# A change to a kernel

A Trainium2 kernel in raw Bass. Each change is traced through the code before it is run; then its result is given, and at the end why.

## The inputs

From the reference program:

~~~python
kernel_name = 'mk_gnn_ffn_d1_gnn_r8_2a9615'
~~~

The reference program's inputs, by name, type and shape:

~~~text
x: float32 [1250, 1024]
src: int32 [20000]
dst: int32 [20000]
edge_type_8: int32 [20000]
L0_gnn_weight: float32 [8, 1024, 1024]
L0_gnn_root: float32 [1024, 1024]
L0_gnn_bias: float32 [1024]
L0_gnn_w_gate: float32 [2048, 1024]
L0_gnn_b_gate: float32 [1024]
L0_ffn_weight: float32 [1024, 1024]
L0_ffn_gamma: float32 [1024]
L0_ffn_beta: float32 [1024]
~~~

## The kernel

This version passes the check below. Parts that the changes do not touch are left out, as marked.

~~~python
import contextlib
from contextlib import ExitStack
import concourse.bass as bass
from concourse import mybir
F32, F32R = mybir.dt.float32, mybir.dt.float32r
F16, BF16, I32 = mybir.dt.float16, mybir.dt.bfloat16, mybir.dt.int32
ALU = mybir.AluOpType
ACT = mybir.ActivationFunctionType
AX = mybir.AxisListType
P = 128
N, D, R, E = 1250, 1024, 8, 20000
TP = 125
NT = N // TP
KT = D // P
H = 512
NH = D // H
EC = E // TP
PAIRS = (E + NT * (2 * P - 1)) // (2 * P)
CH = 2 * PAIRS
AHEAD = 4
GS = 2 * AHEAD
CHX = CH + GS
STG = 4
NB = 5
LN_EPS = 1e-5
MAGIC = 1.5 * 2.0 ** 23
assert PAIRS % AHEAD == 0 and EC % NB == 0
def build(nc, x, src, dst, etype, wall, bias, bgate, wffn, gamma, beta, out):
    ctx = ExitStack()
    with ctx:
        def sb(name, shape, dt):
            return ctx.enter_context(nc.sbuf_tensor(name, shape, dt))
        def sem(name):
            return ctx.enter_context(nc.semaphore(name))
        y_dram = [nc.dram_tensor(f"y_dram{j}", [R * N, H], F32, kind="Internal").ap() for j in range(NH)]
        rz_dram = nc.dram_tensor("rz_dram", [2 * NH * N, H], F32, kind="Internal").ap()
        agg_dram = nc.dram_tensor("agg_dram", [N, H], F32, kind="Internal").ap()
        inv_dram = nc.dram_tensor("inv_dram", [P * NT * R, 1], F32, kind="Internal").ap()
        tern_dram = nc.dram_tensor("tern_dram", [KT * P, D], BF16, kind="Internal").ap()
        y2_dram = nc.dram_tensor("y2_dram", [N, D], F32, kind="Internal").ap()
        xn_dram = nc.dram_tensor("xn_dram", [N, D], F32, kind="Internal").ap()
# ... lines 42 to 47 left out
        gath = sb("gath", [P, 6, H], F32)
# ... lines 49 to 61 left out
        mv = sb("mv", [P, NT, 2], F32)
        stats = sb("stats", [P, 2, 6], F32)
        sm = sb("sm", [P, 64], F32)
        amax = sb("amax", [P, NT], F32)
        def bank(name):
            return ctx.enter_context(nc.psum_tensor(name, [P, H], F32))
# ... lines 68 to 71 left out
        fb = yb + ab
        gb = [yb, ab]
        mb = ab + [perm_b, cnt_b]
        MB = len(mb)
        big = agg[:, :, :].rearrange("p t c -> p (t c)")
        gbig = gath[:, :, :].rearrange("p s c -> p (s c)")
        T = [big[:, i * D:(i + 1) * D] for i in range(5)]
        G = [gbig[:, i * D:(i + 1) * D] for i in range(3)]
        EV = evict[:, :, :].rearrange("p s c -> p (s c)")
# ... lines 81 to 86 left out
        xl_ready = sem("xl_ready")
        tr_ready = sem("tr_ready")
        tr_hi = sem("tr_hi")
        tr_lo = sem("tr_lo")
# ... lines 91 to 105 left out
        w_hi_done = sem("w_hi_done")
        w_lo_done = sem("w_lo_done")
        y_ready = sem("y_ready")
        y_free = sem("y_free")
        y_stored = [sem("y_stored0"), sem("y_stored1")]
        oh_ready = sem("oh_ready")
        oh_used = sem("oh_used")
        eq_ready = sem("eq_ready")
        idx_ready = sem("idx_ready")
        s_inv = sem("s_inv")
        scratch_free = sem("scratch_free")
        agg_set = sem("agg_set")
        agg_out = sem("agg_out")
        icopy = sem("icopy")
        icopy_seen = sem("icopy_seen")
        g_landed = [sem(f"g_landed{i}") for i in range(GS)]
        gw_landed = [sem(f"gw_landed{i}") for i in range(GS)]
        msg_hi_done = sem("msg_hi_done")
        msg_lo_done = sem("msg_lo_done")
        agg_mm = sem("agg_mm")
        agg_added = sem("agg_added")
        root_added = sem("root_added")
        ul_in = sem("ul_in")
        ur_out = sem("ur_out")
        w_kept = sem("w_kept")
        u_summed = sem("u_summed")
        a_in = [sem("a_in0"), sem("a_in1")]
        x_in = [sem("x_in0"), sem("x_in1")]
        z_in = [sem("z_in0"), sem("z_in1")]
        y2_out = [sem("y2_out0"), sem("y2_out1")]
        xn_out = [sem("xn_out0"), sem("xn_out1")]
        s_nm = sem("s_nm")
        th_done = sem("th_done")
        xl2_ready = sem("xl2_ready")
        base_ready = sem("base_ready")
        s_bc = sem("s_bc")
        gate_ready = [sem("gate_ready0"), sem("gate_ready1")]
        gate_taken = sem("gate_taken")
        y2_ready = sem("y2_ready")
        n_ready = sem("n_ready")
        xn_ready = sem("xn_ready")
# ... lines 147 to 170 left out
        OHW = NB * (P + 2 * CH + CH + TP + 3 + NT * R)
        def batch_slot(s):
            at, res = s * OHW, []
            for w in (P, 2 * CH, CH, TP + 3, NT * R):
                res.append(big16[:, at:at + NB * w].rearrange("p (c w) -> p c w", c=NB))
                at += NB * w
            return res
# ... lines 178 to 181 left out
        WS = w_stage[:, :, :].rearrange("p s c -> p (s c)")
        A = [G[0], G[1]]
        Xx = [G[2], T[0]]
        Rr = [T[1], T[2]]
        Zz = [T[3], T[4]]
        Xn = [WS[:, 0:D], WS[:, D:2 * D]]
        Xe = [Xn[0], Xn[1], Xx[0]]
        Ze = [Zz[0], Zz[1], Xx[1]]
        E_ORDER = [NT - 2, NT - 1] + list(range(NT - 2))
        exb, evb = extra[:, :].bitcast(BF16), EV.bitcast(BF16)
        Qb = [exb[:, 0:D], exb[:, D:2 * D], exb[:, 2 * D:3 * D]]
        qT = [q[:, 0:KT * TP].rearrange("p (k n) -> p k n", k=KT) for q in (exb[:, 3 * D:4 * D], evb[:, 0:D])]
        XA = T + G + [X0, X1]
        TR_BEFORE = [(0, 1), (2,), (3, 4), (5, 6, 7), (8, 9)] + [()] * 5
        LN_GROUPS = ((0, 3), (3, NT))
# ... lines 197 to 206 left out
        rows = lambda ap, t: ap[t * TP:(t + 1) * TP, :]
        rz_v = rz_dram.rearrange("(u n) c -> n u c", u=2 * NH)
        f = lambda ap: ap.bitcast(F32)
        pairs_b1 = [0] + [2 if m % 4 == 3 and m < 32 else 1 for m in range(1, 4 * NT - 3)] + [0] * 3
        pairs_c1 = [0] * 2 + [2, 3] * (NT - 1)
        pairs_c2 = [3, 2] * (NT - 2) + [3] + [0] * 3
        assert 2 * sum(pairs_b1) == PAIRS and sum(pairs_c1) + sum(pairs_c2) == PAIRS
        LOOPS = (
# ... lines 215 to 219 left out
        ROOT_R = 17
        def stored(u):
            return (u - 1 if isinstance(u, int) and u > ROOT_R else u) * NT
        def loop(eng, iters):
            return eng.Fori(0, iters) if iters > 1 else contextlib.nullcontext(0)
        def sorts(n, s, m):
            return n == 2 and s * NT + m < EC // NB // 2
        block = ctx.enter_context(nc.Block())
        def with_pairs(n, s, m):
            pairs = LOOPS[n][3]
            if pairs is None:
                return []
            at = sum(pairs[:s * NT + m])
            return range(at, at + pairs[s * NT + m])
        def before(n):
            return sum(lp[1] * sum(lp[3]) for lp in LOOPS[:n] if lp[3] and lp[4] == LOOPS[n][4])
        def lo_half(dve, n0, t):
            for h in range(2):
                dve.wait_ge(tr_hi, n0 + h + 1)
                dst3 = (xt_lo[:, 4 * h:4 * h + 4, t * TP:(t + 1) * TP])
                hi3 = f(xt_hi[:, 4 * h:4 * h + 4, t * TP:(t + 1) * TP])
                dve.tensor_tensor(dst3, tb[h][:, 0:4 * TP].rearrange("p (k n) -> p k n", k=4), hi3,
                                  ALU.subtract).then_inc(tr_lo, 1)
        @block.sync
        def _(sp):
            def load_w(g, k):
                sp.dma_start(w_stage[:, k % STG, :], wall[g * P:(g + 1) * P, :]).then_inc(w_landed[k % STG], 16)
# ... lines 247 to 250 left out
            for t in range(3, NT):
                sp.dma_start(XA[t][0:TP, :], rows(x, t)).then_inc(s_x[t], 16)
                if t < 3 + KT - STG:
                    k = t - 3 + STG
                    sp.wait_ge(w_lo_done, k - STG + 1)
                    load_w(k, k)
            for n, (first, iters, units, _, half) in enumerate(LOOPS):
                table, t0 = ((y_dram[0], 0), (y_dram[1], 8), (rz_dram, 16))[0 if first < 8 else 1 if first < 16 else 2]
                with loop(sp, iters) as i:
                    for s in range(units):
                        u = i * units + (first + s)
                        for m in range(NT):
                            if m < KT:
                                sp.wait_ge(w_lo_done, u * KT + (KT + m - STG + 1))
                                sp.dma_start(w_stage[:, m % STG, :], wall[bass.ds(u * (KT * P) + (KT + m) * P, P), :]
                                             ).then_inc(w_landed[m % STG], 16)
# ... lines 267 to 276 left out
                                for t in range(2):
                                    sp.dma_start(U_left[t][0:TP, :], rz_dram[t * TP:(t + 1) * TP, :]).then_inc(ul_in, 16)
                            if (n, s, m) == (5, 1, 8):
                                sp.wait_ge(agg_added, 2 * PAIRS + MB)
                                sp.dma_start(rz_dram[N:2 * N, :].rearrange("(t p) c -> p t c", p=TP), agg[0:TP, :, :]
                                             ).then_inc(ur_out, 16)
                            if n == 1 and s == 1 and m < KT:
                                sp.wait_ge(tern_c, m + 1)
                                sp.dma_start(tern_dram[m * P:(m + 1) * P, :], tern_out[m % 2]
                                             ).then_inc(tern_st[m % 2], 16)
            for k in range(KT):
                sp.wait_ge(w_lo_done, 21 * KT + k - STG + 1)
                load_w(21 * KT + k, k)
            def load_u(t):
                sp.dma_start(A[t % 2][0:TP, :].rearrange("p (u c) -> p u c", u=2), rz_v[t * TP:(t + 1) * TP, 0:2, :]
                             ).then_inc(a_in[t % 2], 16)
            sp.wait_ge(ur_out, 16)
            for t in range(NT + 2):
                s = t % 2
                if t < NT:
                    if t >= 2:
                        sp.wait_ge(base_ready, t - 1)
                        load_u(t)
                        sp.wait_ge(y2_ready, t - 1)
                    elif t == 1:
                        sp.wait_ge(th_done, 2)
                        sp.wait_ge(tr_ready, 2 * NT + 4)
                    sp.dma_start(Xx[s][0:TP, :], rows(x, t)).then_inc(x_in[s], 16)
                if 2 <= t < NT:
                    sp.wait_ge(y2_ready, t - 1)
                    sp.dma_start(rows(y2_dram, t - 2), Zz[s][0:TP, :]).then_inc(y2_out[s], 16)
                    sp.wait_ge(y2_out[s], 16 * (t // 2))
                    sp.wait_ge(n_ready, t - 1)
                if t < NT:
                    sp.dma_start(Zz[s][0:TP, :].rearrange("p (u c) -> p u c", u=2), rz_v[t * TP:(t + 1) * TP, 2:4, :]
                                 ).then_inc(z_in[s], 16)
                if 2 <= t < NT:
                    sp.wait_ge(xn_ready, t - 1)
                    sp.dma_start(rows(xn_dram, t - 2), Xn[s][0:TP, :]).then_inc(xn_out[s], 16)
            def load_y(v):
                if v >= 3:
                    sp.wait_ge(o_out[v % 3], 16 * (v // 3))
                sp.dma_start(Ze[v % 3][0:TP, :], rows(y2_dram, E_ORDER[v])).then_inc(ze_in[v % 3], 16)
            ternary = tern_dram.rearrange("(o p) c -> p o c", p=P)
            sp.wait_ge(base_ready, NT)
            sp.wait_ge(xl2_ready, NT)
            sp.dma_start(tern_w[1].rearrange("p o k c -> p o (k c)"), ternary[:, 4:8, :]).then_inc(s_tern, 16)
            sp.wait_ge(y2_ready, NT)
            for q in range(2):
                sp.wait_ge(y2_out[q], 16 * (NT // 2 - 1))
                sp.wait_ge(xn_out[q], 16 * (NT // 2 - 1))
            sp.dma_start(Xe[2][0:TP, :], rows(xn_dram, E_ORDER[2])).then_inc(xe_in[2], 16)
            sp.dma_start(tern_w[0].rearrange("p o k c -> p o (k c)"), ternary[:, 0:4, :]).then_inc(s_tern, 16)
            load_y(2)
            for v in range(NT):
                sp.wait_ge(f_done, 2 * (v + 1))
                sp.dma_start(rows(out, E_ORDER[v]), Ze[v % 3][0:TP, :]).then_inc(o_out[v % 3], 16)
                if v + 3 < NT:
                    load_y(v + 3)
            for q in range(3):
                sp.wait_ge(o_out[q], 16 * ((NT + 2 - q) // 3))
        @block.tensor
        def _(pe):
            def transpose_tile(src_tile, n0):
                for h in range(2):
                    if n0 + h >= 2:
                        pe.wait_ge(tr_lo, n0 + h - 1)
                    for q in range(4):
                        ins = pe.transpose(tb[h][:, q * TP:(q + 1) * TP],
                                           src_tile[0:TP, (4 * h + q) * P:(4 * h + q + 1) * P], ident[0:TP, 0:TP])
                    ins.then_inc(tr_ready, 1)
            def transpose_u(t):
                for h, part in enumerate((U_left[t][0:TP, :], agg[0:TP, t, :])):
                    pe.wait_ge(tr_lo, 2 * NT + 2 * t + h - 1)
                    for q in range(4):
                        ins = pe.transpose(tb[h][:, q * TP:(q + 1) * TP], part[:, q * P:(q + 1) * P], ident[0:TP, 0:TP])
                    ins.then_inc(tr_ready, 1)
            def ranks():
                w2 = 2 * EC
                pe.wait_ge(s_const, 7)
                pe.wait_ge(oh_tile, 1)
                for q in range(NT // 2):
                    for n, tri, m in ((2 * q, ones_b, P), (2 * q + 1, low_tri, TP)):
                        if n >= 2:
                            pe.wait_ge(rank_used, n - 1)
                        pe.matmul(ab[n % 2][0:m, 0:w2], tri[:, 0:m], oh_t[:, q * w2:(q + 1) * w2], start=True, stop=True
                                  ).then_inc(rank_ready, 1)
            def chunk(c, e, pair, b):
                pe.wait_ge(msg_lo_done, c + 1)
                if e == 0:
                    pe.wait_ge(agg_added, pair + 1)
                pe.matmul(mb[b][0:TP, :], onehot[:, e, 0:TP], msg_hi[:, e, :], start=e == 0, stop=False)
                pe.matmul(mb[b][0:TP, :], onehot[:, e, 0:TP], msg_lo[:, e, :], start=False, stop=e == 1
                          ).then_inc(agg_mm, 1)
            def sort_batch(b, s):
                ohl, rhs, _, ohlow, oh80 = batches[s]
                pe.wait_ge(oh_ready, b + 1)
                for c in range(NB):
                    end = c == NB - 1
                    pe.matmul(perm_b[:, 0:2 * CH], ohl[:, c, :], rhs[:, c, :], start=False, stop=end, skip_group_check=True)
                    ins = pe.matmul(cnt_b[0:TP, 0:NT * R], ohlow[:, c, 0:TP], oh80[:, c, :], start=False, stop=end,
                                    skip_group_check=True)
                ins.then_inc(oh_used, 1)
            def products(bank_j, s, k, m):
                xh, xl = xt_hi[:, k, m * TP:(m + 1) * TP], xt_lo[:, k, m * TP:(m + 1) * TP]
                o = bank_j[0:TP, :]
                pe.matmul(o, xh, w_hi[:, s, k, :], start=k == 0, stop=False)
                pe.matmul(o, xh, w_lo[:, s, k, :], start=False, stop=False)
                return pe.matmul(o, xl, w_hi[:, s, k, :], start=False, stop=k == KT - 1)
            pe.wait_ge(s_const, 5)
            for n, (first, iters, units, pairs, half) in enumerate(LOOPS):
                with loop(pe, iters) as i:
                    for s in range(units):
                        for m in range(NT):
                            u = i * units + (first + s)
                            if n == 0 and s == 0:
                                for t in TR_BEFORE[m]:
                                    pe.wait_ge(xl_ready, t + 1)
                                    transpose_tile(XA[t], 2 * t)
                                pe.wait_ge(tr_lo, 2 * (m + 1))
                            todo = [(i * (2 * sum(pairs)) + (2 * (before(n) + p) + e + half * CH), e,
                                     i * sum(pairs) + (before(n) + p + half * PAIRS), (before(n) + p) % MB)
                                    for p in with_pairs(n, s, m) for e in range(2)]
                            if (n, s) == (4, 1) and m >= 2:
                                pe.wait_ge(root_added, m - 1)
                            elif (n, s) == (5, 0) and m < 2:
                                pe.wait_ge(root_added, NT - 1 + m)
                            else:
                                pe.wait_ge(y_free, stored(u) + (m + 1))
                            gaps = {}
                            for q in range(len(todo)):
                                gaps.setdefault(KT - 1 - (len(todo) - 1 - q) * 6 // len(todo), []).append(todo[q])
                            for k in range(KT):
                                if m == 0:
                                    pe.wait_ge(w_lo_done, u * KT + (k + 1))
                                ins = products(yb[m % 2], s % 2, k, m)
                                if k == KT - 1:
                                    ins.then_inc(y_ready, 1)
                                for c in gaps.get(k, []):
                                    chunk(*c)
                            if n == 0 and (s, m) == (0, NT - 1):
                                ranks()
                            if n == 1 and s == 1 and m < KT:
                                pe.wait_ge(tern_ready, m + 1)
                                if m >= 2:
                                    pe.wait_ge(tern_c, m - 1)
                                tbb = tb[m % 2][:, :].bitcast(BF16)
                                for k in range(KT):
                                    ins = pe.transpose(tbb[:, k * P:(k + 1) * P], tern_v[m][:, k * P:(k + 1) * P], ident_b[:, :])
# ... lines 426 to 429 left out
                                pe.matmul(cnt_b[0:TP, 0:NT * R], z[:, 0:TP], z[:, 0:NT * R], start=True, stop=True)
                            if sorts(n, s, m):
                                sort_batch(i * (EC // NB // 2) + (s * NT + m), m % 2)
                            if (n, s) == (5, 1) and m in (7, 8):
                                pe.wait_ge(ul_in, 32)
                                pe.wait_ge(agg_added, 2 * PAIRS + MB)
                                transpose_u(m - 7)
            def gate(t, j):
                pe.wait_ge(tr_lo, 2 * NT + 2 * (t + 1))
                if t >= 2:
                    pe.wait_ge(gate_taken, 2 * (t - 2) + j + 1)
                for k in range(KT):
                    if t == 0:
                        pe.wait_ge(w_lo_done, (20 + j) * KT + k + 1)
                    ins = products(gb[t % 2][j], j, k, t)
                ins.then_inc(gate_ready[j], 1)
            def transpose_a(t):
                pe.wait_ge(a_in[t % 2], 16 * (t // 2))
                transpose_tile(A[t % 2], 2 * NT + 2 * t)
            pe.wait_ge(y_free, stored(20) + 2)
            for t, j in ((0, 0), (1, 0), (0, 1), (1, 1)):
                gate(t, j)
            transpose_a(2)
            for t in range(2, NT):
                if t + 1 < NT:
                    transpose_a(t + 1)
                gate(t, 0)
                gate(t, 1)
            def transpose_q(t):
                pe.wait_ge(q_ready, t + 1)
                if t >= 2:
                    pe.wait_ge(qt_done, t - 1)
                else:
                    pe.wait_ge(tr_lo, 4 * NT)
                tbb = tb[t % 2][:, :].bitcast(BF16)
                for k in range(KT):
                    ins = pe.transpose(tbb[:, k * P:k * P + TP], Qb[t % 3][0:TP, k * P:(k + 1) * P], ident_b[0:TP, 0:TP])
                ins.then_inc(qt_ready, 1)
            transpose_q(0)
            transpose_q(1)
            pe.wait_ge(s_tern, 32)
            for t in range(NT):
                pe.wait_ge(qt_done, t + 1)
                for j in range(NH):
# ... lines 474 to 483 left out
        def _(act):
            def tr_half(n, t, h):
                act.wait_ge(tr_ready, n + 1)
                act.activation(xt_hi[:, 4 * h:4 * h + 4, t * TP:(t + 1) * TP],
                               tb[h][:, 0:4 * TP].rearrange("p (k n) -> p k n", k=4), ACT.Copy).then_inc(tr_hi, 1)
            def w_split_hi(landed, s, k):
                act.wait_ge(w_landed[k % STG], landed)
                act.activation(w_hi[:, s, k, :], w_stage[:, k % STG, :], ACT.Copy).then_inc(w_hi_done, 1)
# ... lines 492 to 494 left out
            def sqrt_group(g):
                t0, t1 = LN_GROUPS[g]
                act.wait_ge(sd_ready, g + 1)
                act.activation(mv[0:TP, t0:t1, 1], mv[0:TP, t0:t1, 1], ACT.Sqrt).then_inc(sd_done, 1)
# ... lines 499 to 501 left out
            for n, (first, iters, units, pairs, half) in enumerate(LOOPS):
                with loop(act, iters) as i:
                    for s in range(units):
                        u = i * units + (first + s)
                        for m in range(NT):
                            if n == 0 and s == 0 and m < NT // 2:
                                for t in TR_BEFORE[m]:
                                    for h in range(2):
                                        tr_half(2 * t + h, t, h)
                                if m == 0:
                                    sqrt_group(1)
# ... lines 513 to 517 left out
                            for p in with_pairs(n, s, m):
                                q = before(n) + p
                                for e in range(2):
# ... lines 521 to 523 left out
                                    if half == 0:
                                        act.wait_ge(gw_landed[s6], landed)
                                        scale = w_slot[:, s6, :]
                                    else:
                                        scale = w_all[:, bass.ds(i * (2 * sum(pairs)) + (2 * q + e), 1)]
                                    act.wait_ge(agg_mm, i * (2 * sum(pairs)) + (2 * q + e + half * CH + 1))
# ... lines 530 to 533 left out
                                    act.wait_ge(y_stored[m % 2], stored(u) * 8 + 16 * (m // 2))
                                act.activation(evict[0:TP, m % 2, :], yb[m % 2][0:TP, :], ACT.Copy).then_inc(y_free, 1)
                            if (n, s) == (5, 1) and m in (7, 8):
                                for h in range(2):
                                    tr_half(2 * NT + 2 * (m - 7) + h, m - 7, h)
                            if n == 1 and s == 1 and m < KT:
                                act.wait_ge(tern_t, m + 1)
                                if m >= 2:
                                    act.wait_ge(tern_st[m % 2], 16 * (m // 2))
                                act.activation(tern_out[m % 2], tb[m % 2][:, :].bitcast(BF16), ACT.Copy
                                               ).then_inc(tern_c, 1)
            act.wait_ge(y_ready, 20 * NT)
            for k in range(KT):
                w_split_hi(16 * (21 * 2 + k // STG + 1), 1, k)
            def tanh(t):
                s = t % 2
                if t >= 2:
                    act.wait_ge(y2_ready, t - 1)
                    act.activation(Rr[s][0:TP, :], A[s][0:TP, :], ACT.Tanh).then_inc(th_done, 1)
                else:
                    act.wait_ge(ur_out, 16)
                    for h, part in enumerate((U_left[t][0:TP, :], agg[0:TP, t, :])):
                        ins = act.activation(Rr[s][0:TP, h * H:(h + 1) * H], part, ACT.Tanh)
                    ins.then_inc(th_done, 1)
                act.wait_ge(th_done, t + 1)
                act.wait_ge(x_in[s], 16 * (t // 2 + 1))
                act.wait_ge(s_nm, 1)
                act.activation(A[s][0:TP, :], Xx[s][0:TP, :], ACT.Identity, bias=nmean[0:TP, t:t + 1],
                               scale=mv[0:TP, t, 1:2]).then_inc(xl2_ready, 1)
            for t in range(2):
                tanh(t)
            for t in range(NT):
                if t + 2 < NT:
                    for h in range(2):
                        tr_half(2 * NT + 2 * (t + 2) + h, t + 2, h)
                act.wait_ge(sd_ready, t + 3)
                act.activation(sm[0:TP, 0:1], sm[0:TP, 0:1], ACT.Sqrt).then_inc(sd_done, 1)
                if t + 2 < NT:
                    tanh(t + 2)
            for t in range(NT):
                act.wait_ge(qt_ready, t + 1)
                if t >= 2:
                    act.wait_ge(f_ready, 2 * (t - 1))
                act.activation(qT[t % 2], tb[t % 2][:, :].bitcast(BF16).rearrange("p (k n) -> p k n", k=KT)[:, :, 0:TP],
                               ACT.Copy).then_inc(qt_done, 1)
                if t + 3 < NT:
                    act.wait_ge(q_ready, t + 1)
                    act.dma_start(Xe[t % 3][0:TP, :], rows(xn_dram, E_ORDER[t + 3])).then_inc(xe_in[t % 3], 16)
        @block.vector
        def _(dve):
            steps = [0]
            def done(ins):
                steps[0] += 1
                ins.then_inc(s_dve, 1)
                dve.wait_ge(s_dve, steps[0])
            dve.sem_inc(agg_added, MB)
            def row_stats(tile, mean_var, wait=True):
                for h in range(2):
                    done(dve.bn_stats(stats[0:TP, h, :], tile[:, h * H:(h + 1) * H]))
                done(dve.bn_aggr(mean_var, stats[0:TP, 0:2, :].rearrange("p a b -> p (a b)")))
            def normalise(t):
                dve.tensor_scalar(XA[t][0:TP, :], XA[t][0:TP, :], mv[0:TP, t, 0:1], mv[0:TP, t, 1:2], ALU.subtract, ALU.mult
                                  ).then_inc(xl_ready, 1)
            for g, (t0, t1) in enumerate(LN_GROUPS):
                for t in range(t0, t1):
                    dve.wait_ge(s_x[t], 16)
                    row_stats(XA[t][0:TP, :], mv[0:TP, t, :])
                dve.tensor_scalar(mv[0:TP, t0:t1, 1], mv[0:TP, t0:t1, 1], LN_EPS, None, ALU.add).then_inc(sd_ready, 1)
                dve.wait_ge(sd_done, g + 1)
# ... lines 603 to 605 left out
                if g == 0:
                    for t in range(2):
                        lo_half(dve, 2 * t, t)
            for t in range(2, NT):
                lo_half(dve, 2 * t, t)
            dve.wait_ge(s_edges, 48)
            done(dve.tensor_copy(srcf, ei[0]))
# ... lines 613 to 618 left out
            tl = cur
            done(dve.scalar_tensor_tensor(lowf, tl, -float(TP), dstf, ALU.mult, ALU.add))
            for t in range(NT):
                ins = dve.tensor_scalar(oh_t[:, t * EC:(t + 1) * EC], tl, float(t), None, ALU.is_equal)
            ins.then_inc(oh_tile, 1)
            done(dve.tensor_copy(typf, ex[11].bitcast(I32)))
            done(dve.scalar_tensor_tensor(k80, tl, float(R), typf, ALU.mult, ALU.add))
            done(dve.scalar_tensor_tensor(bfld, typf, float(P), lowf, ALU.mult, ALU.add))
            done(dve.tensor_scalar(bfld, bfld, 1.0, None, ALU.add))
            for o in range(KT):
# ... lines 629 to 656 left out
            o3 = oh_t.rearrange("p (t c) -> p t c", t=NT)
            done(dve.tensor_tensor(v3, v3, delta_t[0:TP, :].unsqueeze(2).to_broadcast([TP, NT, EC]), ALU.add))
            done(dve.tensor_tensor(rankV, rankV, oh_t, ALU.mult))
            done(dve.tensor_reduce(pcf, rankV.rearrange("p (t c) -> p c t", t=NT), AX.X, ALU.add))
            pos_i, lane_i = tile_a.bitcast(I32), tile_b.bitcast(I32)
# ... lines 662 to 667 left out
            i128 = cumT[:, 2 * CHX:2 * CHX + CH]
            done(dve.tensor_scalar(i128, iota[:, :], float(P), None, ALU.mult))
            done(dve.memset(ca, float(NT - 1)))
            done(dve.memset(cb, float(NT - 1)))
# ... lines 672 to 675 left out
            done(dve.tensor_copy(tile_i[0:1, :], ca[0:1, :].rearrange("o (c e) -> o c e", e=2)[:, :, 0]))
            dve.tensor_scalar(low_s[:, :], ca, float(R), None, ALU.mult).then_inc(scratch_free, 1)
            dve.wait_ge(part_out, 1)
            done(dve.tensor_scalar(thr, psums[:, 0:1], 1.0 / (D * D), None, ALU.mult))
            done(dve.tensor_scalar(thr, thr, 0.7, None, ALU.mult))
            done(dve.tensor_scalar(nthr, thr, -1.0, None, ALU.mult))
            for o in range(KT):
                dve.wait_ge(s_wf[o % 2], 16 * (KT // 2 + o // 2 + 1))
# ... lines 684 to 686 left out
                dve.wait_ge(tern_ready, o + 1)
                done(dve.scalar_tensor_tensor(G2b, w, 1.0, tern_v[o], ALU.mult, ALU.mult, accum_out=asum[:, o:o + 1]))
                dve.scalar_tensor_tensor(G2b, tern_v[o], 1.0, tern_v[o], ALU.mult, ALU.mult,
                                         accum_out=asum[:, KT + o:KT + o + 1]).then_inc(wf_used, 1)
                dve.wait_ge(wf_used, KT + o + 1)
# ... lines 692 to 696 left out
            def bc(ap, w):
                return ap.unsqueeze(2).to_broadcast([TP, NB, w])
            def io(w):
                return iota[0:TP, 0:w].unsqueeze(1).to_broadcast([TP, NB, w])
            with dve.Fori(0, 2) as i:
                for b20 in range(EC // NB // 2):
# ... lines 703 to 710 left out
                    dve.wait_ge(eq_ready, b + 1)
                    dve.tensor_tensor(rhs[:, :, 0:CH], eq, bc(cols(srcf), CH), ALU.mult)
                    dve.tensor_tensor(rhs[:, :, CH:2 * CH], eq, bc(cols(bfld), CH), ALU.mult).then_inc(oh_ready, 1)
            dve.wait_ge(oh_used, EC // NB + 2)
            sv = big[:, 0:4 * CH].rearrange("p (a c) -> p a c", a=4)
# ... lines 716 to 728 left out
            done(dve.tensor_scalar(sv[:, 0, :], sv[:, 0, :], 0.0, None, ALU.max))
            done(dve.scalar_tensor_tensor(idx_all[:, 0, 0:CH], sv[:, 0, :], float(N), perm_b[:, 0:CH], ALU.mult, ALU.add))
            done(dve.scalar_tensor_tensor(sv[:, 1, :], low, float(NT * R), sv[:, 0, :], ALU.mult, ALU.add))
            done(dve.tensor_tensor(idx_all[:, 1, 0:CH], sv[:, 1, :], low_s[:, 0:CH], ALU.add))
            dve.tensor_copy(low_s[:, 0:CH], low).then_inc(idx_ready, 1)
            def split(c, at, half):
                e, s6, n = at % 2, at % GS, c + half * CH
                factor = w_slot[:, s6, :] if half == 0 else w_all[:, bass.ds(c, 1)]
                dve.wait_ge(agg_mm, n + 1)
                dve.tensor_scalar(onehot[:, e, 0:TP], iota[:, 0:TP], low_s[:, bass.ds(c, 1)], None, ALU.is_equal)
                dve.wait_ge(msg_hi_done, n + 1)
                dve.scalar_tensor_tensor(msg_lo[:, e, :], gslot[s6], factor, f(msg_hi[:, e, :]),
                                         ALU.mult, ALU.subtract).then_inc(msg_lo_done, 1)
                if half == 0:
                    dve.tensor_copy(w_all[:, bass.ds(c, 1)], w_slot[:, s6, :]).then_inc(w_kept, 1)
            def add(p, at, half):
                v = dve.value_load(tile_i[0:1, bass.ds(p, 1)], min_val=0, max_val=NT - 1)
                dve.wait_ge(agg_mm, 2 * p + (2 * half * PAIRS + 4))
                dve.wait_ge(agg_added, p + (half * PAIRS + MB))
                acc = agg[0:TP, bass.ds(v, 1), :]
                dve.tensor_tensor(acc, acc, mb[at % MB][0:TP, :].unsqueeze(1), ALU.add).then_inc(agg_added, 1)
            def edges(first, last, half):
                def step(p, at):
                    for e in range(2):
                        split(2 * p + (2 + e), 2 * at + 2 + e, half)
                    add(p, at, half)
                n = (last - first - (last == PAIRS)) // AHEAD
                if n > 1:
                    with dve.Fori(0, n) as i:
                        for j in range(AHEAD):
                            step(i * AHEAD + (first + j), first + j)
                    first += n * AHEAD
                for p in range(first, last):
                    if p + 1 < PAIRS:
                        step(p, p)
                    else:
                        add(p, p, half)
            dve.wait_ge(idx_ready, 2)
            for half in range(NH):
                split(0, 0, half)
                split(1, 1, half)
                dve.wait_ge(agg_set, 16 * (half + 1))
                if half == 0:
                    edges(0, PAIRS, 0)
                    continue
                at = sum(pairs_c1[:NT])
                edges(0, at, 1)
                for m in range(NT):
                    edges(at, at + pairs_c1[NT + m], 1)
                    at += pairs_c1[NT + m]
                    dve.wait_ge(y_ready, ROOT_R * NT + m + 1)
                    dve.wait_ge(agg_added, PAIRS + at + MB)
                    dve.tensor_tensor(agg[0:TP, m, :], yb[m % 2][0:TP, :], agg[0:TP, m, :], ALU.add).then_inc(root_added, 1)
                    dve.wait_ge(root_added, m + 1)
                edges(at, PAIRS, 1)
            done(dve.tensor_tensor(nmean[0:TP, :], mv[0:TP, :, 0], mv[0:TP, :, 1], ALU.mult))
            dve.tensor_scalar(nmean[0:TP, :], nmean[0:TP, :], -1.0, None, ALU.mult).then_inc(s_nm, 1)
            for t in range(2):
                lo_half(dve, 2 * NT + 2 * t, t)
            mvt = sm[0:TP, 2:4]
            for t in range(NT):
                s = t % 2
                r, xx, z, xn = (b[s][0:TP, :] for b in (Rr, Xx, Zz, Xn))
                dve.wait_ge(base_ready, t + 1)
                for j in range(NH):
                    dve.wait_ge(gate_ready[j], t + 1)
                    dve.tensor_tensor(z[:, j * H:(j + 1) * H], gb[t % 2][j][0:TP, :], z[:, j * H:(j + 1) * H], ALU.add
                                      ).then_inc(gate_taken, 1)
                dve.wait_ge(gate_taken, 2 * t + 2)
                done(dve.tensor_tensor(z, z, r, ALU.mult))
                dve.tensor_tensor(z, z, xx, ALU.add).then_inc(y2_ready, 1)
                dve.wait_ge(y2_ready, t + 1)
                row_stats(z, mvt)
                done(dve.tensor_scalar(sm[0:TP, 1:2], mvt[:, 1:2], LN_EPS, LN_EPS, ALU.add, ALU.mult))
                dve.tensor_tensor(sm[0:TP, 0:1], sm[0:TP, 1:2], mvt[:, 1:2], ALU.add).then_inc(sd_ready, 1)
                if t >= 2:
                    dve.wait_ge(xn_out[s], 16 * (t // 2))
                else:
                    dve.wait_ge(s_bc, 48)
                dve.scalar_tensor_tensor(xn, z, mvt[:, 0:1], X0[0:TP, :], ALU.subtract, ALU.mult).then_inc(n_ready, 1)
                if t + 2 < NT:
                    lo_half(dve, 2 * NT + 2 * (t + 2), t + 2)
                dve.wait_ge(sd_done, t + 3)
                done(dve.reciprocal(sm[0:TP, 0:1], sm[0:TP, 0:1]))
                dve.wait_ge(n_ready, t + 1)
                dve.scalar_tensor_tensor(xn, xn, sm[0:TP, 0:1], X1[0:TP, :], ALU.mult, ALU.add).then_inc(xn_ready, 1)
                dve.wait_ge(xn_ready, t + 1)
                dve.tensor_reduce(amax[0:TP, t:t + 1], xn, AX.X, ALU.max, apply_absolute_value=True).then_inc(xn_maxed, 1)
            dve.wait_ge(xn_maxed, NT)
            dve.tensor_reduce(gmx[0:TP, :], amax[0:TP, :], AX.X, ALU.max).then_inc(gm_in, 1)
            dve.wait_ge(part_out, 2)
            done(dve.tensor_scalar(tot_n, psums[:, 1:2], 1.0, None, ALU.max))
            done(dve.reciprocal(tot_n, tot_n))
            done(dve.tensor_tensor(alpha, psums[:, 0:1], tot_n, ALU.mult))
            dve.wait_ge(gm_out, 1)
            done(dve.tensor_scalar(gms[0:TP, :], gms[0:TP, :], 1e-8, 1.0 / 127.0, ALU.max, ALU.mult))
            done(dve.reciprocal(qinv[0:TP, :], gms[0:TP, :]))
            done(dve.tensor_tensor(outscale[0:TP, :], gms[0:TP, :], alpha[0:TP, :], ALU.mult))
            for t in range(NT + 2):
                if t < NT:
                    a = Xe[t % 3][0:TP, :]
                    if t >= 2:
                        dve.wait_ge(xe_in[t % 3], 16 * (t // 3 + (t % 3 == 2)))
                    done(dve.tensor_scalar(a, a, qinv[0:TP, :], 127.0, ALU.mult, ALU.min))
                    done(dve.tensor_scalar(a, a, -127.0, MAGIC, ALU.max, ALU.add))
                    if t >= 3:
                        dve.wait_ge(qt_ready, t - 2)
                    dve.tensor_scalar(Qb[t % 3][0:TP, :], a, -MAGIC, None, ALU.add).then_inc(q_ready, 1)
                if t >= 2:
# ... lines 838 to 841 left out
                    for j in range(NH):
                        dve.wait_ge(f_ready, 2 * m + j + 1)
                        zj = z[:, j * H:(j + 1) * H]
                        dve.scalar_tensor_tensor(zj, fb[2 * (m % 2) + j][0:TP, :], outscale[0:TP, :], zj, ALU.mult, ALU.add
                                                 ).then_inc(f_done, 1)
        @block.gpsimd
        def _(pool):
# ... lines 849 to 859 left out
            def w_split_lo(done_hi, s, k):
                pool.wait_ge(w_hi_done, done_hi)
                pool.tensor_tensor(w_lo[:, s, k, :], w_stage[:, k % STG, :], f(w_hi[:, s, k, :]), ALU.subtract
                                   ).then_inc(w_lo_done, 1)
            for k in range(KT):
                w_split_lo(k + 1, 0, k)
            def triangles():
                pool.wait_ge(tr_lo, 2 * NT)
                pool.memset(ones_b, 1.0)
                pool.memset(low_tri, 1.0).then_inc(s_const, 1)
                pool.wait_ge(s_const, 6)
                pool.affine_select(out=low_tri, in_=low_tri, compare_op=ALU.is_gt, fill=0.0, base=0,
                                   pattern=[[1, 128]], channel_multiplier=-1).then_inc(s_const, 1)
            def load_ffn(o):
                if o >= 2:
                    pool.wait_ge(wf_used, o - 1)
                if o >= KT:
                    pool.wait_ge(scratch_free, 1)
                pool.dma_start(T[o % 2], wffn[(o % KT) * P:(o % KT + 1) * P, :]).then_inc(s_wf[o % 2], 16)
            def part_sum(n):
                pool.wait_ge(part_in, n + 1)
                pool.partition_all_reduce(psums[:, 0:2], both, P, bass.bass_isa.ReduceOp.add).then_inc(part_out, 1)
# ... lines 882 to 894 left out
            def set_agg(half):
                pool.dma_start(agg[0:TP, :, :], bias[half * H:(half + 1) * H].unsqueeze(0).unsqueeze(0).to_broadcast([TP, NT, H])
                               ).then_inc(agg_set, 16)
            for n, (first, iters, units, pairs, half) in enumerate(LOOPS):
# ... lines 899 to 935 left out
                                pool.dma_start(rz_dram[0:N, :], agg_dram, accum_op=ALU.add, max_dma_last_dim=4 * H
                                               ).then_inc(u_summed, 16)
                            if n == 0 and s == 0 and m == 5:
                                triangles()
                            if n == 0 and s == 0 and 6 <= m:
                                load_ffn(2 * m - 12)
                                load_ffn(2 * m - 11)
                            if n == 0 and (s, m) == (1, 2):
                                part_sum(0)
                            if n == 1 and s == 0 and m < KT:
                                load_ffn(KT + m)
                            if n == 1 and (s, m) == (1, NT - 1):
                                part_sum(1)
            for k in range(KT):
                w_split_lo(21 * KT + k + 1, 1, k)
            for q in range(2):
                pool.wait_ge(y_stored[q], 8 * stored(20))
            pool.dma_start(EV[0:TP, :], bgate.unsqueeze(0).to_broadcast([TP, D])).then_inc(s_bc, 16)
            pool.wait_ge(agg_added, 2 * PAIRS + MB)
            pool.wait_ge(th_done, 2)
            pool.wait_ge(tr_ready, 2 * NT + 4)
            for ap, dest in ((gamma, X0), (beta, X1)):
                pool.dma_start(dest[0:TP, :], ap.unsqueeze(0).to_broadcast([TP, D])).then_inc(s_bc, 16)
            pool.wait_ge(s_bc, 48)
            for t in range(NT):
                s = t % 2
                a, xx, r, z = (b[s][0:TP, :] for b in (A, Xx, Rr, Zz))
                pool.wait_ge(xl2_ready, t + 1)
                pool.tensor_tensor(r, r, a, ALU.subtract)
                pool.tensor_tensor(xx, xx, a, ALU.add)
                pool.wait_ge(z_in[s], 16 * (t // 2 + 1))
                pool.tensor_tensor(z, z, EV[0:TP, :], ALU.add).then_inc(base_ready, 1)
            pool.wait_ge(gm_in, 1)
            pool.partition_all_reduce(gms[0:TP, :], gmx[0:TP, :], TP, bass.bass_isa.ReduceOp.max).then_inc(gm_out, 1)
def kernel(**inputs):
    import numpy as np
    from concourse import bacc
    from concourse.bass_utils import run_bass_kernel_spmd
    a = {k: np.asarray(v) for k, v in inputs.items()}
    rel, root, wg = a["L0_gnn_weight"], a["L0_gnn_root"], a["L0_gnn_w_gate"]
    mats = [(rel[r], j) for j in range(NH) for r in range(R)]
# ... lines 977 to 985 left out
    args = [nc.dram_tensor(f"in_{k}", v.shape, mybir.dt.from_np(v.dtype), kind="ExternalInput").ap()
            for k, v in arrays.items()]
    args.append(nc.dram_tensor("out_y", (N, D), F32, kind="ExternalOutput").ap())
# ... lines 989 to 992 left out
~~~

## The check

Each version is built for the chip and then run in the instruction-level simulator with its race detector on. The run must end, and the outputs must be finite and agree with the reference within bounds. A version can fail by a data race, a semaphore race, a deadlock, NaN or inf, wrong values, a read of memory that it has not written, or a refusal by the build. The simulator fills memory that was never written with NaN and refuses most reads of bytes that still belong to an earlier tile.

## Change 1, to the kernel above

~~~diff
--- before.py
+++ after.py
@@ -126,6 +126,8 @@
         agg_added = sem("agg_added")
         root_added = sem("root_added")
         ul_in = sem("ul_in")
+        s_bg = sem("s_bg")
+        up_in = sem("up_in")
         ur_out = sem("ur_out")
         w_kept = sem("w_kept")
         u_summed = sem("u_summed")
@@ -291,19 +293,23 @@
                 sp.dma_start(A[t % 2][0:TP, :].rearrange("p (u c) -> p u c", u=2), rz_v[t * TP:(t + 1) * TP, 0:2, :]
                              ).then_inc(a_in[t % 2], 16)
             sp.wait_ge(ur_out, 16)
+            sp.wait_ge(w_lo_done, 22 * KT)
+            for t in (2, 3):
+                sp.dma_start(Xn[t % 2][0:TP, :].rearrange("p (u c) -> p u c", u=2), rz_v[t * TP:(t + 1) * TP, 0:2, :]
+                             ).then_inc(up_in, 16)
             for t in range(NT + 2):
                 s = t % 2
                 if t < NT:
                     if t >= 2:
                         sp.wait_ge(base_ready, t - 1)
                         load_u(t)
-                        sp.wait_ge(y2_ready, t - 1)
+                        sp.wait_ge(y2_ready, 2 * (t - 1))
                     elif t == 1:
                         sp.wait_ge(th_done, 2)
                         sp.wait_ge(tr_ready, 2 * NT + 4)
                     sp.dma_start(Xx[s][0:TP, :], rows(x, t)).then_inc(x_in[s], 16)
                 if 2 <= t < NT:
-                    sp.wait_ge(y2_ready, t - 1)
+                    sp.wait_ge(y2_ready, 2 * (t - 1))
                     sp.dma_start(rows(y2_dram, t - 2), Zz[s][0:TP, :]).then_inc(y2_out[s], 16)
                     sp.wait_ge(y2_out[s], 16 * (t // 2))
                     sp.wait_ge(n_ready, t - 1)
@@ -321,7 +327,7 @@
             sp.wait_ge(base_ready, NT)
             sp.wait_ge(xl2_ready, NT)
             sp.dma_start(tern_w[1].rearrange("p o k c -> p o (k c)"), ternary[:, 4:8, :]).then_inc(s_tern, 16)
-            sp.wait_ge(y2_ready, NT)
+            sp.wait_ge(y2_ready, 2 * NT)
             for q in range(2):
                 sp.wait_ge(y2_out[q], 16 * (NT // 2 - 1))
                 sp.wait_ge(xn_out[q], 16 * (NT // 2 - 1))
@@ -405,7 +411,7 @@
                                 pe.wait_ge(y_free, stored(u) + (m + 1))
                             gaps = {}
                             for q in range(len(todo)):
-                                gaps.setdefault(KT - 1 - (len(todo) - 1 - q) * 6 // len(todo), []).append(todo[q])
+                                gaps.setdefault(KT - 1 - (len(todo) - 1 - q) * 8 // len(todo), []).append(todo[q])
                             for k in range(KT):
                                 if m == 0:
                                     pe.wait_ge(w_lo_done, u * KT + (k + 1))
@@ -444,14 +450,18 @@
                     ins = products(gb[t % 2][j], j, k, t)
                 ins.then_inc(gate_ready[j], 1)
             def transpose_a(t):
-                pe.wait_ge(a_in[t % 2], 16 * (t // 2))
-                transpose_tile(A[t % 2], 2 * NT + 2 * t)
+                if t < 4:
+                    pe.wait_ge(up_in, 32)
+                else:
+                    pe.wait_ge(a_in[t % 2], 16 * (t // 2))
+                transpose_tile((Xn if t < 4 else A)[t % 2], 2 * NT + 2 * t)
             pe.wait_ge(y_free, stored(20) + 2)
             for t, j in ((0, 0), (1, 0), (0, 1), (1, 1)):
                 gate(t, j)
             transpose_a(2)
+            transpose_a(3)
             for t in range(2, NT):
-                if t + 1 < NT:
+                if 2 < t < NT - 1:
                     transpose_a(t + 1)
                 gate(t, 0)
                 gate(t, 1)
@@ -548,7 +558,7 @@
             def tanh(t):
                 s = t % 2
                 if t >= 2:
-                    act.wait_ge(y2_ready, t - 1)
+                    act.wait_ge(y2_ready, 2 * (t - 1))
                     act.activation(Rr[s][0:TP, :], A[s][0:TP, :], ACT.Tanh).then_inc(th_done, 1)
                 else:
                     act.wait_ge(ur_out, 16)
@@ -791,14 +801,15 @@
                 r, xx, z, xn = (b[s][0:TP, :] for b in (Rr, Xx, Zz, Xn))
                 dve.wait_ge(base_ready, t + 1)
                 for j in range(NH):
+                    zj, rj, xj = (b[:, j * H:(j + 1) * H] for b in (z, r, xx))
                     dve.wait_ge(gate_ready[j], t + 1)
-                    dve.tensor_tensor(z[:, j * H:(j + 1) * H], gb[t % 2][j][0:TP, :], z[:, j * H:(j + 1) * H], ALU.add
-                                      ).then_inc(gate_taken, 1)
-                dve.wait_ge(gate_taken, 2 * t + 2)
-                done(dve.tensor_tensor(z, z, r, ALU.mult))
-                dve.tensor_tensor(z, z, xx, ALU.add).then_inc(y2_ready, 1)
-                dve.wait_ge(y2_ready, t + 1)
-                row_stats(z, mvt)
+                    dve.tensor_tensor(zj, gb[t % 2][j][0:TP, :], zj, ALU.add).then_inc(gate_taken, 1)
+                    dve.wait_ge(gate_taken, 2 * t + j + 1)
+                    done(dve.tensor_tensor(zj, zj, rj, ALU.mult))
+                    dve.tensor_tensor(zj, zj, xj, ALU.add).then_inc(y2_ready, 1)
+                    dve.wait_ge(y2_ready, 2 * t + j + 1)
+                    done(dve.bn_stats(stats[0:TP, j, :], zj))
+                done(dve.bn_aggr(mvt, stats[0:TP, 0:2, :].rearrange("p a b -> p (a b)")))
                 done(dve.tensor_scalar(sm[0:TP, 1:2], mvt[:, 1:2], LN_EPS, LN_EPS, ALU.add, ALU.mult))
                 dve.tensor_tensor(sm[0:TP, 0:1], sm[0:TP, 1:2], mvt[:, 1:2], ALU.add).then_inc(sd_ready, 1)
                 if t >= 2:
@@ -950,13 +961,13 @@
                 w_split_lo(21 * KT + k + 1, 1, k)
             for q in range(2):
                 pool.wait_ge(y_stored[q], 8 * stored(20))
-            pool.dma_start(EV[0:TP, :], bgate.unsqueeze(0).to_broadcast([TP, D])).then_inc(s_bc, 16)
+            pool.dma_start(EV[0:TP, :], bgate.unsqueeze(0).to_broadcast([TP, D])).then_inc(s_bg, 16)
             pool.wait_ge(agg_added, 2 * PAIRS + MB)
             pool.wait_ge(th_done, 2)
             pool.wait_ge(tr_ready, 2 * NT + 4)
             for ap, dest in ((gamma, X0), (beta, X1)):
                 pool.dma_start(dest[0:TP, :], ap.unsqueeze(0).to_broadcast([TP, D])).then_inc(s_bc, 16)
-            pool.wait_ge(s_bc, 48)
+            pool.wait_ge(s_bg, 16)
             for t in range(NT):
                 s = t % 2
                 a, xx, r, z = (b[s][0:TP, :] for b in (A, Xx, Rr, Zz))
~~~

### Trace

1. The diff, in order.
   - Two semaphores are added: `s_bg` and `up_in`.
   - SP: after `ur_out`, a wait `w_lo_done >= 22 * KT`, then loads of u-tiles 2 and 3 into `Xn[0]` and `Xn[1]` (halves of `w_stage`), each adding 16 to `up_in`. Waits on `y2_ready` are doubled.
   - PE: the gap spacing factor goes from 6 to 8. `transpose_a` for t = 2, 3 reads `Xn` after `up_in >= 32`. `transpose_a(3)` moves before the loop, whose condition becomes `2 < t < NT - 1`.
   - ACT: the `y2_ready` wait in `tanh` is doubled.
   - DVE: the add, multiply, add and `bn_stats` run per half, with `y2_ready` incremented per half.
   - Pool: the `bgate` load counts on `s_bg`; the wait `s_bc >= 48` becomes `s_bg >= 16`.

2. Preload into `Xn`. `Xn[0]` is `WS[:, 0:D]` with D = 1024, so it covers stage slots 0 and 1; `Xn[1]` covers 2 and 3. Can a weight split still be reading those slots? The initial splits give KT = 8 counts to `w_lo_done`, units 0 to 19 bring it to 21*8 = 168, and the tail `w_split_lo(21 * KT + k + 1, 1, k)` brings it to 176 = 22*KT. Pool's subtraction reads `w_stage` and waits `w_hi_done`, so ACT's read is finished too. At 176 all readers are done. The ternary part of `w_stage`, if any, is not printed. `rz_v[..., 0:2, :]` holds the left sum and the half stored under `ur_out`; SP has waited `ur_out >= 16`, and earlier in its stream read the first tiles of the left sum into `U_left` (the wait before that lies in left-out lines). The preload is sound as far as the printed lines show.

3. Gap spacing. For 2 entries the slots are 7 - 1*8//2 = 3, then 7. For 4: 1, 3, 5, 7. For 6: 7 - 40//6 = 1, then 2, 3, 5, 6, 7. All lie within 0..7, and the order of entries is unchanged. Does an earlier chunk wait on something behind it? A chunk waits `msg_lo_done` and `agg_added`, fed by ACT messages placed before ACT's eviction for the same m, so no product of this m is needed. This closes.

4. Transpose loop. `transpose_a(2)` and `(3)` run ahead; then t = 3 does 4, t = 4 does 5, up to t = 8 doing 9; t = 2 does none. Eight tiles in order, so the `tr_ready` numbering holds. For tile 3 the wait is `tr_lo >= 2*NT + 6 - 1 = 2*NT + 5`, which DVE reaches at its t = 0 `lo_half` for tile 2, after the `xn` write. So PE's tile-3 transpose needs DVE to go past `n_ready` at t = 0.

5. `y2_ready` counts. DVE now adds 2 per t; SP at t = 2 waits 2, at t = 9 waits 16; the final wait is 20 = 2*NT; ACT `tanh(2)` waits 2. These agree. Per-half ordering on DVE is guarded by `gate_taken >= 2t + j + 1`, `done`, and `y2_ready >= 2t + j + 1`, and `bn_aggr` follows both `done` stats. This part is sound.

6. Who orders ACT's Tanh read of `A[s]` after its load? Formerly PE's `transpose_a(2)` waited `a_in[0] >= 16`, and ACT's `tr_half` waited for `tr_ready` from that transpose, so ACT had the load behind it. Now `transpose_a(2)` waits only `up_in`. The actual lines in `tanh(2)` are `act.wait_ge(y2_ready, 2 * (t - 1))`, then `act.activation(Rr[s][0:TP, :], A[s][0:TP, :], ACT.Tanh)`. No `a_in` wait is there.

7. Is there another path? SP at t = 2 waits `base_ready >= 1`, issues `load_u(2)` into `A[0]` with `a_in[0]`, then waits `y2_ready >= 2`. DVE reaches `y2_ready` = 2 from `base_ready >= 1`, the gates and `z`, none of which waits `a_in[0]`. `x_in[0]` is waited by ACT only after the Tanh, and it belongs to another DMA. The Trainium skill's DMA page says a DMA's data is known landed only when the full increment of its semaphore has arrived, and that DMAs on one queue are not ordered by it. So for t = 2 and likewise t = 3, the Tanh read of `A` is unordered with the DMA that writes it. For t >= 4, PE again waits `a_in[t % 2] >= 16 * (t // 2)`, so the later tiles are covered. Finding: a data race on `A[0]`.

8. Does ACT get that far? Its tail loop at t = 0 does both halves of tile 2 (`tr_ready` up to 2*NT + 6, from `transpose_a(2)`, whose waits are `tr_lo` up to 2*NT + 4 and `up_in` 32), then `sd_ready >= 3`. DVE increments `sd_ready` twice in the layer norm groups and once at t = 0, so 3 is reached. Then `tanh(2)` executes. Yes.

9. The `s_bc` split. Pool now adds only gamma and beta: 2*16 = 32. DVE at t = 0 still runs `else: dve.wait_ge(s_bc, 48)`, which the diff leaves alone. Formerly the three loads summed exactly to 48. No other printed increment exists. DVE therefore stops for ever at t = 0, before `xn` is written. This is a certain hang. Its place: DVE's `sd_ready` increment to 3 stands before that wait, so step 8 still happens while DVE is stuck.

10. Another hazard: DVE's `xn` write at t = 0 goes to `Xn[0]` while PE's tile-2 transpose may read it, because DVE waits only `gate_ready[1] >= 1`, and PE does `gate(1, 1)` and `transpose_a(2)` after `gate(0, 1)`. It is a write-after-read with no order, but DVE never passes the `s_bc` wait in this version. It is masked.

11. `EV` and pool: the `z + EV` add waits `s_bg >= 16`, one DMA, complete. X0 and X1 are used on DVE only, after its own `s_bc` wait. This is sound apart from the count.

12. Weighing. Two faults are met: the unordered Tanh read of `A[0]` at ACT's `tanh(2)`, and the DVE wait for 48 with 32 available. The hang is certain; but it is only seen when every engine has come to rest, and ACT runs the Tanh read before that, on every schedule, with no edge from the load. A detector that judges by ordering would report the race at that access. If it judged by actual overlap, the hang would remain, since the load may have landed by then. The forecast is a data race, with the hang as the close second.

Verdict before the run: it fails with a data race (chance of passing: 2 in 100).

### Result

The version failed with a data race.

~~~text
RaceCondition: Single-core race (core 0)
READ(gath) without proper synchronization with prior op WRITE(gath) that updates a_in0 to 16, but this READ only waited on a_in0 >= 0. The prior op is SDMA packets on HWDGE queue of SP (qSPDynamicHW) engines 0,1,2,3,4 (#396 on engine 0).
Prior Instruction I-1542 :  SP DMACopy wait:S[base_ready]>=1 out=[dt.float32@gath_set:[[3072, 125], [512, 2], [1, 512]]] in=[dt.float32@rz_dram_set+128000:[[512, 125], [640000, 2], [1, 512]]] queue=qSPDynamicHW mode=Copy oob_is_err=True cce_op=AluOpType.bypass single_packet=False ant_dge_precooked=True  update:S[a_in0]+=16
Current Instruction I-10210 : ACT Activation wait:S[y2_ready]>=2 out=[dt.float32@agg_set+1024:[[5120, 125], [1, 1024]]] in=[dt.float32@gath_set:[[3072, 125], [1, 1024]], 0, 1, 0] func=ActivationFunctionType.Tanh  update:S[th_done]++1
~~~

## Trying a fix

Step 7 found it. The read of `gath` is `tanh(2)` reading `A[0]` after `y2_ready` >= 2; the write is `load_u(2)`, which brings `a_in0` to 16. `tanh` needs its own `a_in` wait. Steps 9 and 10 name the count and the `Xn` overwrite mended beside it.

~~~diff
--- before.py
+++ after.py
@@ -560,4 +560,5 @@
                 if t >= 2:
                     act.wait_ge(y2_ready, 2 * (t - 1))
+                    act.wait_ge(a_in[s], 16 * (t // 2))
                     act.activation(Rr[s][0:TP, :], A[s][0:TP, :], ACT.Tanh).then_inc(th_done, 1)
                 else:
@@ -816,5 +817,6 @@
                     dve.wait_ge(xn_out[s], 16 * (t // 2))
                 else:
-                    dve.wait_ge(s_bc, 48)
+                    dve.wait_ge(s_bc, 32)
+                    dve.wait_ge(tr_ready, 2 * NT + 6 + 2 * t)
                 dve.scalar_tensor_tensor(xn, z, mvt[:, 0:1], X0[0:TP, :], ALU.subtract, ALU.mult).then_inc(n_ready, 1)
                 if t + 2 < NT:
~~~

ACT now waits for each load before Tanh; the next load into that slot follows `base_ready`, hence this wait. `s_bc` reaches 32. The `tr_ready` waits of 2*NT+6 and 2*NT+8 hold each `xn` write behind the transpose. They need `tr_lo` of only 2*NT+4 and 2*NT+6, which DVE has supplied by then, so no cycle follows. Left-out uses of `w_stage` remain a risk. Chance of passing: 88 in 100.

The patched version passed the check.

The run confirms that the race is gone and the check passes; the patched version was not run on a chip. The `a_in` wait cures the fault. For t >= 4 it repeats order that PE and `tr_half` already give. The preload stays, but the `xn` writes at t = 0 and 1 now wait for PE. No run tested the `s_bc` and `tr_ready` lines alone. PE could wait on `a_in` instead, giving up the early transposes.

## Why change 1 failed

The rule is in the message, and the Trainium skill's DMA page agrees: only the full semaphore increment shows that data has landed. Before the change, ACT's Tanh had that order only through PE's wait on the load and ACT's wait for PE's transpose. A chip could read stale bytes too.

For the `xn` write, the rule is that an overwrite must be ordered after the last read of the old bytes.

The trace in hindsight. Steps 6 and 7 decided it, and step 8, which showed that ACT gets there, holds as well.

Step 11 is too wide in "X0 and X1 are used on DVE only": `XA` ends with `X0, X1`, so SP loads them and PE transposes them earlier. DVE also normalises them there, before any `s_bc` wait. The step holds only for the gamma and beta copies, which in the printed lines DVE alone reads.

The hang of step 9 was not reached, since the race stopped the version first; the patched version waits for 32. Step 10's unordered `Xn` write was likewise not reached; the patched version waits `tr_ready` >= 2*NT + 6 at t = 0 and 2*NT + 8 at t = 1. DVE has by then given the `tr_lo` counts that these transposes need.

Step 2 rested partly on left-out lines; no fault was reported there.

To carry over. When a consumer is moved off a DMA-filled buffer to another copy, check every other reader of the old buffer for a wait that it had only through that consumer. When a DMA moves to a new semaphore, recount every remaining wait on the old one.
